# A change to a kernel

A Trainium2 kernel in raw Bass. Each change is traced through the code before it is run; then its result is given, and at the end why.

## The inputs

From the reference program:

~~~python
kernel_name = 'mk_audio_tower_d1_tok_audfeat768_r4_b19ad9'
~~~

The reference program's inputs, by name, type and shape:

~~~text
x: float32 [32, 125, 192]
L0_tok_w: float32 [192, 1]
L0_tok_b: float32 [1]
L0_attn_w_qkv: float32 [576, 192]
L0_attn_b_qkv: float32 [576]
L0_attn_w_proj: float32 [192, 192]
L0_attn_b_proj: float32 [192]
L0_attn_sw_qkv: float32 [576]
L0_attn_sw_proj: float32 [192]
L0_attn_s_a1: float32 [1]
L0_attn_s_attn: float32 [1]
L0_attn_s_a2: float32 [1]
L0_attn_s_a3: float32 [1]
L0_ffn_scale: float32 [192]
L0_ffn_gate_w: float32 [16, 192]
L0_ffn_gate_b: float32 [16]
L0_ffn_w1: float32 [16, 192, 384]
L0_ffn_b1: float32 [16, 384]
L0_ffn_w2: float32 [16, 192, 192]
L0_ffn_b2: float32 [16, 192]
~~~

## The kernel

This version passes the check below. Parts that the changes do not touch are left out, as marked.

~~~python
from contextlib import ExitStack
import numpy as np
import concourse.bass as bass
from concourse import mybir
ALU = mybir.AluOpType
ACT = mybir.ActivationFunctionType
AX = mybir.AxisListType.X
F32 = mybir.dt.float32
F16 = mybir.dt.float16
BF16 = mybir.dt.bfloat16
I8 = mybir.dt.int8
I16 = mybir.dt.int16
I32 = mybir.dt.int32
U16 = mybir.dt.uint16
B, N, C = 32, 125, 192
KEEP = 88
H, DH = 12, 16
E, FF = 16, 192
T = B * KEEP
TT = T // 128
NQ = B // 4
NT = 3 * NQ
MAIN = 96
TAIL = 32
HC = 3
CA, CB = 128, C - 128
STEP = 256
TOPK = 4
REGION = T
NBLK = E * REGION // STEP
ROWS = 128 * NT
FILL = 1024
NFILL = -(-(NBLK + 1) * STEP // FILL)
NS = T * TOPK // STEP + E - 1
UNROLL = 8
ROW = 2 * C + 16
OUTSIDE = 65536
XS = 16.0
WS = 64.0
LN_EPS = 1e-5
C0 = 0.35815147
SPREAD = 112
G7 = 7.0 / (1.0 + float(np.exp(-1.702 * 7.0)))
TINY = 2.0 ** -60
NEG = -3.0e38
POS = 3.0e38
RATIO_M = float(np.float32((4.0 / 3.0) * (1.0 - 2.0 ** -9) * (1.0 + 2.0 ** -20))) * 2.0 ** 112
def audio_tower(nc, x, tok_w, tok_b, w_qkv, b_qkv, w_proj, b_proj, sw_qkv, sw_proj, s_a1, s_attn,
                s_a2, s_a3, ffn_scale, gate_w, gate_b, w1, b1, w2, b2, out):
    ctx = ExitStack()
    with ctx:
        def sb(name, shape, dt):
            return ctx.enter_context(nc.sbuf_tensor(name, shape, dt))
        def pb(name, shape, dt):
            return ctx.enter_context(nc.psum_tensor(name, shape, dt))
        def sem(name):
            return ctx.enter_context(nc.semaphore(name))
        out_rows = out.rearrange("b n c -> (b n) c")
        region = nc.dram_tensor("region", (NFILL * FILL // STEP, STEP, ROW), I16, kind="Internal").ap()
        region_rows = region.rearrange("k p c -> (k p) c")
        y_dram = nc.dram_tensor("expert_rows", (ROWS * TOPK, C), F32, kind="Internal").ap()
# ... lines 62 to 64 left out
        def carve(shape, dt, size):
            count = int(np.prod(shape)) * size
            words = (count + 3) // 4
            view = arena[:, used[0]:used[0] + words].bitcast(dt) if dt != F32 else arena[:, used[0]:used[0] + words]
            used[0] += words
            if len(shape) == 2:
                return view.rearrange("p (a b) -> p a b", a=shape[0])
            if len(shape) == 3:
                return view.rearrange("p (a b c) -> p a b c", a=shape[0], b=shape[1])
            return view
# ... lines 75 to 113 left out
        WA = sb("WA", [128, 768 + C], F16)
        WD = sb("WD", [128, 768 + C], F16)
# ... lines 116 to 177 left out
        dest = [sb(f"dest{i}", [128, 2], I32) for i in range(8)]
        rk = [sb(f"rk{i}", [128, 2], F32) for i in range(2)]
        rkj = [sb(f"rkj{i}", [128, 2, 4], F32) for i in range(2)]
        extra = sb("extra", [128, 3 * E], F32)
        stb = sb("stb", [128, NT, 6], F32)
        best = sb("best", [128, 3, 8], F32)
        keep4 = sb("keep4", [128, 3, 8], F32)
        keyv = sb("keyv", [128, 3, E], F32)
        slots = [sb(f"slots{i}", [128, 3, TOPK], I32) for i in range(3)]
        newton = sb("newton", [128, 2, 3], F32)
        first_slot = sb("first_slot", [128, E], F16)
        W4 = sb("W4", [128, NT, TOPK], F32)
        wsum = sb("wsum", [128, NT], F32)
        wrec = sb("wrec", [128, NT], F32)
        idt = sb("idt", [128, NT], F32)
        lowi = sb("lowi", [128, 128], F16)
        ones_h = sb("ones_h", [128, 128], F16)
        valid = sb("valid", [128, 3], F32)
        bad = sb("bad", [128, 3], F32)
        pcol = sb("pcol", [128, 4], F32)
        ebase = sb("ebase", [128, E], F32)
        eidx = sb("eidx", [128, E], F32)
        ones_e = sb("ones_e", [128, E], F32)
        cnt = sb("cnt", [128, E], F32)
        nbi = sb("nbi", [128, 2, E], I32)
        nbf = sb("nbf", [128, E], F32)
        ends = [sb(f"ends{i}", [128, 2 * E], F32) for i in range(2)]
        ejunk = sb("ejunk", [128, 3, E], F32)
        tv = sb("tv", [128, 12], F32)
        tdiag = sb("tdiag", [128, 2, 64], F16)
        tabi = sb("tabi", [128, 2, 80], I32)
        own = sb("own", [128, 64, 2], F32)
        packf = sb("packf", [128, 16, 4], F32)
        packh = sb("packh", [128, 16], F32)
        packi = sb("packi", [128, 8, 2], I32)
        packw = sb("packw", [128, 10], I32)
        digits = sb("digits", [128, 4], F32)
        pS = pb("pS", [128, 4, 512], F32)
        pP = pb("pP", [128, 2, 1024], BF16)
        pO = pb("pO", [128, 512], F32)
        pX = pb("pX", [128, 512], F32)
        proj_ps = pP[:, 1, 512:896].bitcast(F32)
        s_all = pS[:, :, 0:HC * KEEP]
        u_all = S_u[:, :, :].rearrange("p (j c) m -> p j (c m)", j=4)
        xsel_ps = [pS[:, 2 * i:2 * i + 2, :].rearrange("p b (t c) -> p (b t) c", t=2)[:, 0:3, 0:C] for i in range(2)]
        bc_ps = [pO[:, 0:4 * N].rearrange("p (b n) -> p b n", b=4), pX[:, 0:4 * N].rearrange("p (b n) -> p b n", b=4)]
        wT_ps = [pP[:, i, :].bitcast(F16) for i in range(2)]
        wpT_ps = pS[:, 3, :].bitcast(BF16)[:, 0:HC * C].rearrange("p (c n) -> p c n", c=HC)
        xT_ps = pX[:, 0:C].bitcast(F16).rearrange("p (k n) -> p k n", k=3)
        v_ps = pX[0:MAIN, 0:2 * C].rearrange("p (b c) -> p b c", b=2)
        first_ps = [pX] + [pS[:, j, :] for j in range(4)] + [pO]
        v_first = [bank[0:MAIN, 0:2 * C].rearrange("p (b c) -> p b c", b=2) for bank in (pX, pS[:, 0, :])]
        rT_ps = [pX[:, 0:C * m].bitcast(F16).rearrange("p (k n) -> p k n", k=3) for m in (2, 1)]
        expert_ps = pX[:, 0:3 * E].rearrange("p (i e) -> p i e", i=3)
        cnt_ps = pP[:, 0, :].bitcast(F32)[:, 0:E]
        tab_ps = pP[:, 1, :].bitcast(F32)[:, 0:2 * 64].rearrange("p (v t) -> p v t", v=2)
        hidG = [pS[:, i, 0:STEP] for i in range(2)]
        hidL = [pS[:, 2 + i, 0:STEP] for i in range(2)]
        hidC = [pP[:, i, :].bitcast(F32)[:, 0:STEP] for i in range(2)]
        y_ps = pX[:, 0:2 * C].rearrange("p (j c) -> p j c", j=2)
        tp_ps = pO[:, 0:3 * STEP // 2].bitcast(F16).rearrange("p (k n) -> p k n", k=3)
        names = """tok_loaded small_loaded pads_zeroed nat_loaded nat8 nat_wide zeroed wt_ps wt_done consts
            iota_ready masks_ready
            scored score_ready diag_ready bcast tied ranked picked gathered evac_x stat_a stat_b var1 root1
            norm1 high1 low1 pool_steps xT_tail xr_filled xr_drained qk_cast v_8 v_cast
            scores_ready u_ready max_ready w_ready g_ready rho_ready pow_ready sq_ready e_ready
            sum_ready sum1_ready ln_ready y_ready ratio_ready rb_ready p_ready pT_ready pTs_ready o_ready
            o8_ready oq_ready proj_ready pr_a pr_b resid stats2
            dve_chain root2 var2 ssq2 base_ready norm2 high2 low2 tT_drained ter_copied coeffs
            spread log_ready root_ready
            stage_scaled bias_scaled stage_high stage_low extra_loaded extra_scaled extra_high extra_low extra_zero
            rows_zeroed route_consts masked gsub_ready exp_ready slots_ready
            counted tabs_spread table_cols tabs_ready own_ready weights_ready
            tp_filled tp_drained h_ready l_done gs_ready a_ready hi_ready lo_ready lot_ready ave_ready te_copied mm2_done y_out dest_ready
            tails_zeroed rk_done combined out_stored""".split()
        s = {n: sem(n) for n in names}
        row_sent = [sem(f"row_sent{i}") for i in range(3)]
        step_loaded = [sem(f"step_loaded{i}") for i in range(4)]
        y_sent = [sem(f"y_sent{i}") for i in range(4)]
        y_loaded = [sem(f"y_loaded{i}") for i in range(NQ)]
        x_loaded = [sem(f"x_loaded{i}") for i in range(4)]
        stage_loaded = [sem(f"stage_loaded{i}") for i in range(2)]
        K_UQ, K_X, K_IX, K_GB, K_C, K_NB2, K_KK, K_CO, K_TINY = range(9)
        def k(col):
            return kf[:, col:col + 1]
        def low_halves(eng, pairs, full, done):
            eng.tensor_tensor(pairs[:, :, C:256], full[:, :, CA:C], pairs[:, :, CA:C], ALU.subtract).then_inc(done, 1)
            eng.tensor_tensor(pairs[:, :, 256:384], full[:, :, 0:CA], pairs[:, :, 0:CA], ALU.subtract).then_inc(done, 1)
        LAST = NT + 6
        def quad_at(st, phase):
            q = (st - phase) // 3
            return q if (st - phase) % 3 == 0 and 0 <= q < NQ else None
        COEFFS, NORM, TURN, GATE, RANK, SEND = 5, 6, 7, 7, 8, 9
        TAILQ = NQ - 2
        def fill_order():
            order = []
            for st in range(LAST):
                i, nxt = st % 3, st // 3 + 1 < NQ
                if nxt:
                    order += [(st, "qk", 1)] if i == 1 else [(st, "v", 0)] if i == 2 else [(st, "x", 0), (st, "x", 1)]
                    order += [(st, "qk", 2), (st, "qk", 3)] if i == 1 else []
                if nxt and i != 1:
                    order += [(st, "x", 2)] if i == 0 else [(st, "v", 1)]
                if quad_at(st, RANK) is not None:
                    order += [("rank", quad_at(st, RANK))]
                if quad_at(st, TURN) is not None:
                    order += [("rows", quad_at(st, TURN), m) for m in range(2)]
                if nxt and i == 1:
                    order += [(st, "qk", 4)]
                if quad_at(st, GATE) is not None:
                    order += [("gate", quad_at(st, GATE))]
                if nxt and i < 2:
                    order += [(st, "qk", 5 * i)]
            return {name: 11 + n for n, name in enumerate(order)}
        FILLS = fill_order()
        def fill(*name):
            return FILLS[name]
        def sends(st):
            return SENDS[st]
        SENDS, queue = [], []
        for st in range(LAST):
            if st <= NT and quad_at(st, SEND) is not None:
                queue += [(quad_at(st, SEND), n) for n in range(3 * TOPK)]
            if st > NT and quad_at(st, RANK) is not None:
                queue += [(quad_at(st, RANK), n) for n in range(3 * TOPK)]
            room = 5 if st == NT else len(queue) if st > NT else (1, 4, 7)[st % 3]
            SENDS.append(queue[:room])
            del queue[:room]
        def tile_slots(eng, slot):
            for st in range(LAST):
                slot(st, st, st // 3)
        COLUMNS = ((0, FF, 0), (FF + CA, 2 * FF, FF), (FF, FF + CA, 2 * CA))
        def step_slots(eng, begin, slot):
            last = NS // UNROLL
            for st in range(2 * UNROLL):
                if st % UNROLL == 0:
                    begin(st // UNROLL)
                slot(st, st, st // UNROLL)
            with eng.Fori(2, last) as it:
                begin(it)
                for u in range(UNROLL):
                    slot(2 * UNROLL + u, it * UNROLL + u, it)
            for st in range(UNROLL * last, NS + 7):
                if st % UNROLL == 0:
                    begin(st // UNROLL)
                slot(st, st, st // UNROLL)
        ROUTE_CONSTS = 38
        def active(st, lag):
            return lag <= st < NS + lag
        block = ctx.enter_context(nc.Block())
        @block.sync
        def _(sp):
            def small(dst, src):
                sp.dma_start(dst, src, allow_slow_non_contiguous=True).then_inc(s["small_loaded"], 16)
            sp.dma_start(wtok[:, :], tok_w.rearrange("c o -> (o c)").partition_broadcast(N)).then_inc(s["tok_loaded"], 16)
            for g in range(4):
                for lo, hi in ((0, SPREAD), (SPREAD, N)):
                    sp.dma_start(x_in[lo:hi, 8 * g:8 * g + 8, :],
                                 x[8 * g:8 * g + 8, lo:hi].rearrange("b n c -> n b c")).then_inc(x_loaded[g], 16)
            for col, v in enumerate((tok_b, s_a1, s_attn, s_a2, s_a3)):
                small(sc[:, col:col + 1], v.partition_broadcast(128))
            sp.dma_start(w_nat, w_qkv.rearrange("(j p) c -> p j c", p=MAIN)).then_inc(s["nat_loaded"], 16)
            sp.dma_start(wp_nat, w_proj.rearrange("(j p) c -> p j c", p=MAIN)).then_inc(s["nat_loaded"], 16)
            small(sw_n[:, 0:6], sw_qkv.rearrange("(j p) -> p j", p=MAIN))
            small(sw_n[:, 6:8], sw_proj.rearrange("(j p) -> p j", p=MAIN))
            small(vA[:, :], sw_qkv[2 * C:3 * C].partition_broadcast(128))
            small(vB[:, :], b_qkv[2 * C:3 * C].partition_broadcast(128))
            small(pA[:, :], sw_proj.partition_broadcast(128))
            small(pB[:, :], b_proj.partition_broadcast(128))
            small(fs[0:CA, 0:1], ffn_scale[0:CA].unsqueeze(1))
            for p in (0, 64):
                small(fs[p:p + CB, 1:2], ffn_scale[CA:C].unsqueeze(1))
            sp.wait_ge(s["pads_zeroed"], 2)
            for j in range(4):
                for dst, src in ((qkA, sw_qkv), (qkB, b_qkv)):
                    small(dst[32 * j:32 * j + DH, :],
                          src[0:2 * C].rearrange("(c j d) -> j d c", j=4, d=DH)[j])
            sp.wait_ge(s["extra_zero"], 1)
            gT = gate_w.rearrange("e c -> c e")
            for dst, src in ((extra[:, 0:E], gT[0:CA]), (extra[0:CB, E:2 * E], gT[CA:C]),
                             (extra[64:64 + CB, E:2 * E], gT[CA:C]),
                             (extra[64:65, 2 * E:3 * E], gate_b.partition_broadcast(1)),
                             (extra[96:97, 2 * E:3 * E], gate_b.partition_broadcast(1))):
                sp.dma_start(dst, src, allow_slow_non_contiguous=True).then_inc(s["extra_loaded"], 16)
            def load_pair(r, e):
                st, two = stage_in[r], bass.ds(e, 2)
                loads = [(st[:, :, 0:384], w1[two, 0:CA, :]), (st[:, :, 768:960], w2[two, 0:CA, :])]
                for p in (0, 64):
                    loads += [(st[p:p + CB, :, 384:768], w1[two, CA:C, :]), (st[p:p + CB, :, 960:1152], w2[two, CA:C, :])]
                for dst, src in loads:
                    sp.dma_start(dst, src.rearrange("e k f -> k e f")).then_inc(stage_loaded[r], 16)
                for p in (64, 96):
                    sp.dma_start(st[p:p + 1, :, 1152:1536], b1[two, :].unsqueeze(0)).then_inc(stage_loaded[r], 16)
                    sp.dma_start(st[p:p + 1, :, 1536:1728], b2[two, :].unsqueeze(0)).then_inc(stage_loaded[r], 16)
            sp.wait_ge(s["zeroed"], 8)
            def fill_rows(f):
                sp.dma_start(region_rows[FILL * f:FILL * f + FILL].rearrange("(p j) c -> p j c", p=128),
                             zrow[:, 0:ROW].unsqueeze(1).broadcast_to([128, FILL // 128, ROW])).then_inc(s["rows_zeroed"], 16)
            zwide = zrow[:, 0:2 * C].bitcast(F32).unsqueeze(1)
            y_rows = y_dram.rearrange("(q i p r) c -> i q p r c", i=3, p=128, r=TOPK)
            for dst in [y_rows[i, :, KEEP:MAIN] for i in range(3)] + [y_rows[2, :, MAIN + KEEP - 2 * TAIL:128]]:
                sp.dma_start(dst.rearrange("q p r c -> q (p r) c"),
                             zwide[0:NQ].broadcast_to([NQ, 8 * TOPK, C])).then_inc(s["rows_zeroed"], 16)
            for m in range(2):
                load_pair(m, 2 * m)
            sp.wait_ge(s["route_consts"], ROUTE_CONSTS)
            for m in range(2, E // 2 + 1):
                for f in range(*((0, 24) if m == 2 else (24, 34) if m == 3 else (34, NFILL) if m == 4 else (0, 0))):
                    fill_rows(f)
                if m < E // 2:
                    sp.wait_ge(s["stage_low"], 12 * (m - 1))
                    load_pair(m % 2, 2 * m)
            for r in range(3):
                sp.wait_ge(row_sent[r], 16 * 12 * len(range(r, NQ, 3)))
            sp.wait_ge(s["tabs_ready"], 1)
            def load_step(st, p, it):
                b = st % 4
                if st >= NS:
                    return
                k = sp.value_load(tabi[0:1, 1, bass.ds(p + 8, 1)], min_val=0, max_val=NBLK)
                if st >= 4:
                    sp.wait_ge(s["tp_filled"], p - 3)
                    sp.wait_ge(s["dest_ready"], p - 3)
                sp.dma_start(xb[b], region[bass.ds(k, 1)].rearrange("o (j p) c -> p (o j) c", p=128)).then_inc(step_loaded[b], 16)
            step_slots(sp, lambda it: None, load_step)
            for b in range(4):
                sp.wait_ge(y_sent[b], 32 * ((NS + 3 - b) // 4))
            for n in range(NT):
                sp.dma_start(ybuf[n], y_tiles[n]).then_inc(y_loaded[n // 3], 16)
            sp.wait_ge(s["out_stored"], 16 * 3 * NQ)
        @block.gpsimd
        def _(pool):
            pool.memset(qkA[:, :], 0.0).then_inc(s["pads_zeroed"], 1)
            pool.memset(qkB[:, :], 0.0).then_inc(s["pads_zeroed"], 1)
            pool.memset(extra[:, :], 0.0).then_inc(s["extra_zero"], 1)
            for t in (idf, idh, idb):
                pool.memset(t[:, :], 0.0).then_inc(s["iota_ready"], 1)
            pool.memset(ones[:, :], 1.0).then_inc(s["iota_ready"], 1)
            pool.memset(lower[:, :], 1.0).then_inc(s["iota_ready"], 1)
            pool.wait_ge(s["iota_ready"], 5)
            for t in (idf, idh, idb):
                pool.affine_select(out=t[:, :], in_=t[:, :], compare_op=ALU.not_equal, fill=1.0, base=0,
                                   pattern=[[-1, 128]], channel_multiplier=1).then_inc(s["masks_ready"], 1)
            pool.affine_select(out=lower[:, :], in_=lower[:, :], compare_op=ALU.is_gt, fill=0.0, base=0,
                               pattern=[[-1, N]], channel_multiplier=1).then_inc(s["masks_ready"], 1)
            pool.iota(iota[:, :], [[1, MAIN]], base=0, channel_multiplier=0,
                      allow_small_or_imprecise_dtypes=True).then_inc(s["masks_ready"], 1)
            for t in (WA[:, :], WD[:, :], zrow[:, :], stage_in[0][:, :, 1152:1728], stage_in[1][:, :, 1152:1728], vq[0][:, :, :, :], vq[1][:, :, :, :], wp_wide):
                pool.memset(t, 0.0).then_inc(s["zeroed"], 1)
            def low_extra():
                pool.wait_ge(s["extra_high"], 3)
                for done, (dst, a, b) in enumerate(((gws[:, 1, :], extra[:, 0:E], gws[:, 0, :]),
                                                    (gws[0:CB, 3, :], extra[0:CB, E:2 * E], gws[0:CB, 2, :]),
                                                    (gws[96:128, 3, :], extra[96:128, 2 * E:3 * E], gws[96:128, 3, :]))):
                    pool.wait_ge(s["extra_low"], done)
                    pool.tensor_tensor(dst, a, b, ALU.subtract).then_inc(s["extra_low"], 1)
            def low_pair(m, e, r, first, issued):
                st, two = stage_in[r], bass.ds(e, 2)
                pool.wait_ge(s["stage_high"], m * 8 + 8)
                parts = [(slice(0, 128), 0, w1s, a, b - a, to) for a, b, to in COLUMNS]
                parts += [(slice(0, CB), 2, w1s, 384 + a, b - a, to) for a, b, to in COLUMNS]
                parts += [(slice(0, 128), 0, w2s, 768, C, 0), (slice(0, CB), 2, w2s, 960, C, 0)]
                parts += [(slice(96, 128), 3, w1s, 1152 + a, b - a, to) for a, b, to in COLUMNS]
                parts += [(slice(96, 128), 3, w2s, 1536, C, 0)]
                for done, (rows, kind, ws, at, width, to) in enumerate(parts):
                    if done or not first:
                        pool.wait_ge(s["stage_low"], m * 12 + done)
                    if done == 8:
                        for ring, count in enumerate(issued):
                            if count:
                                pool.wait_ge(row_sent[ring], 16 * count)
                    pool.tensor_tensor(ws[rows, min(kind + 1, 3), two, to:to + width], st[rows, :, at:at + width],
                                       ws[rows, kind, two, to:to + width], ALU.subtract).then_inc(s["stage_low"], 1)
                pool.wait_ge(s["stage_low"], m * 12 + 12)
            def pick_tokens(g):
                if g >= 2:
                    pool.wait_ge(s["gathered"], g - 1)
                for j in range(4):
                    b = 4 * g + j
                    pool.wait_ge(s["ranked"], b + 1)
                    pool.tensor_scalar(pick[g % 2][:, j, :], iota[:, :], rank[:, b:b + 1], None,
                                       ALU.is_equal).then_inc(s["picked"], 1)
            pool.memset(lowi[:, :], 1.0).then_inc(s["route_consts"], 1)
            pool.memset(ones_h[:, :], 1.0).then_inc(s["route_consts"], 1)
            pool.memset(ones_e[:, :], 1.0).then_inc(s["route_consts"], 1)
            pool.memset(keep4[:, :, 4:8], NEG).then_inc(s["route_consts"], 1)
            pool.iota(idt[:, :], [[128, NT]], base=0, channel_multiplier=1,
                      allow_small_or_imprecise_dtypes=True).then_inc(s["route_consts"], 1)
            pool.iota(pcol[:, 0:4], [[0, 4]], base=0, channel_multiplier=1,
                      allow_small_or_imprecise_dtypes=True).then_inc(s["route_consts"], 1)
            pool.iota(ebase[:, :], [[REGION, E]], base=0, channel_multiplier=0,
                      allow_small_or_imprecise_dtypes=True).then_inc(s["route_consts"], 1)
            pool.iota(eidx[:, :], [[1, E]], base=1, channel_multiplier=0,
                      allow_small_or_imprecise_dtypes=True).then_inc(s["route_consts"], 1)
            pool.iota(first_slot[:, :], [[REGION // 128, E]], base=0, channel_multiplier=0,
                      allow_small_or_imprecise_dtypes=True).then_inc(s["route_consts"], 1)
            pool.wait_ge(s["route_consts"], 9)
            for t in [tEr] + tEb + avE:
                pool.memset(t[64:128, :], 0.0).then_inc(s["route_consts"], 1)
            pool.wait_ge(s["route_consts"], 18)
            pool.affine_select(out=lowi[:, :], in_=lowi[:, :], compare_op=ALU.is_ge, fill=0.0, base=0,
                               pattern=[[1, 128]], channel_multiplier=-1).then_inc(s["route_consts"], 1)
            routed = [18]
            for t, v in [(buf, XS) for buf in [tEr] + tEb] + [(buf, XS * WS) for buf in avE]:
                for row in (64, 96):
                    routed[0] += 1
                    pool.wait_ge(s["route_consts"], routed[0])
                    pool.memset(t[row:row + 1, :], v).then_inc(s["route_consts"], 1)
            pool.wait_ge(s["route_consts"], ROUTE_CONSTS - 1)
            pool.memset(zrow[:, 2 * C + 8:ROW].bitcast(F32), float(OUTSIDE // TOPK)).then_inc(s["route_consts"], 1)
            pool.wait_ge(s["route_consts"], ROUTE_CONSTS)
            pool.wait_ge(s["zeroed"], 8)
            pool.wait_ge(s["masks_ready"], 5)
            pool.wait_ge(s["score_ready"], 1)
            for g in range(NQ + 3):
                if g < NQ:
                    if g >= 4:
                        pool.wait_ge(s["bcast"], g - 3)
                    pool.tensor_tensor(diag[g % 4], idf[0:N, 0:N].unsqueeze(1).broadcast_to([N, 4, N]),
                                       scoreb[:, 4 * g:4 * g + 4].unsqueeze(2).broadcast_to([N, 4, N]),
                                       ALU.mult).then_inc(s["diag_ready"], 1)
                if g >= 3:
                    pick_tokens(g - 3)
                if g == 4:
                    low_extra()
                    pool.wait_ge(s["extra_low"], 3)
            def low_x(q):
                pool.wait_ge(s["norm1"], 3 * q + 3)
                pool.wait_ge(s["high1"], q + 1)
                low_halves(pool, xw, xn, s["low1"])
            def settled():
                pool.sem_inc(s["pool_steps"], 1)
            def cast_qk(st, r, c):
                pool.wait_ge(s["xr_drained"], fill(st if c else st - 1, "qk", c) + 1)
                settled()
                pool.tensor_copy((qT, kT)[c // HC][r][:, c % HC, :], qk8[:, c, :]).then_inc(s["qk_cast"], 1)
            def low_rows(q):
                pool.wait_ge(s["high2"], q + 1)
                low_halves(pool, rows[q % 3], tn, s["low2"])
            def send_row(q, n):
                i, m = n // TOPK, n % TOPK
                pool.wait_ge(s["slots_ready"], q + 1)
                pool.wait_ge(s["low2"], 2 * q + 2)
                pool.indirect_dma_start(region_rows, bass.IndirectOffsetOnAxis(ap=slots[q % 3][:, i, m:m + 1], axis=0),
                                        rows[q % 3][:, i, :].bitcast(I16), None, bounds_check=E * REGION - 1,
                                        oob_is_err=False).then_inc(row_sent[q % 3], 16)
            def cast_v(q, r, h):
                pool.wait_ge(s["v_8"], 2 * q + (h + 1))
                settled()
                for b in range(2):
                    pool.tensor_copy(vq[r][:, 2 * h + b, :, 0:DH],
                                     v8[0:MAIN, 2 * h + b, :].rearrange("p (h d) -> p h d", d=DH)).then_inc(s["v_cast"], 1)
            low_x(0)
            low_x(1)
            def slot(st, n, q):
                i, rn = st % 3, (st // 3 + 1) % 2
                pending = list(sends(st))
                if quad_at(st, TURN) is not None and quad_at(st, TURN) < TAILQ:
                    low_rows(quad_at(st, TURN))
                if st == NT:
                    for q_, n_ in pending[:2]:
                        send_row(q_, n_)
                    del pending[:2]
                if 2 <= st <= NT + 1:
                    pool.wait_ge(s["o8_ready"], n - 1)
                    if st >= 3:
                        pool.wait_ge(s["proj_ready"], n - 2)
                    settled()
                    pool.tensor_copy(oq[:, :], o8[:, :]).then_inc(s["oq_ready"], 1)
                if i == 0 and st < NT:
                    low_pair(q, q * 2, st // 3 % 2, st == 0,
                             [sum(q_ % 3 == ring for t in range(st) for q_, _ in sends(t)) for ring in range(3)])
                if pending and pending[0] == (0, 0):
                    pool.wait_ge(s["rows_zeroed"], 16 * NFILL + 64)
                if st // 3 + 1 < NQ:
                    if i == 1:
                        for c in range(2 * HC):
                            cast_qk(st, rn, c)
                            if pending:
                                send_row(*pending.pop(0))
                    if i == 2:
                        cast_v(q + 1, rn, 0)
                        cast_v(q + 1, rn, 1)
                if i == 2 and st // 3 + 2 < NQ:
                    low_x(q + 2)
                for q_, n_ in pending:
                    send_row(q_, n_)
            tile_slots(pool, slot)
            for r in range(3):
                pool.wait_ge(row_sent[r], 16 * 12 * len(range(r, NQ, 3)))
            for buf in act_f:
                pool.memset(buf[CB:128, 1, :], 0.0).then_inc(s["tails_zeroed"], 1)
            def send_rows(st, p, it):
                b = (st - 7) % 4
                if active(st, 7):
                    pool.wait_ge(s["y_out"], p - 6)
                    pool.wait_ge(s["dest_ready"], p - 6)
                    settled()
                    for j in range(2):
                        pool.indirect_dma_start(y_dram, bass.IndirectOffsetOnAxis(ap=dest[(st - 7) % 8][:, j:j + 1], axis=0),
                                                ysb[b][:, j, :], None, bounds_check=ROWS * TOPK - 1,
                                                oob_is_err=False).then_inc(y_sent[b], 16)
            step_slots(pool, lambda it: None, send_rows)
        @block.scalar
        def _(act):
            act.wait_ge(s["zeroed"], 8)
            act.wait_ge(s["nat8"], 8)
            act.activation(w_wide[:, :, 0:C], w_i8, ACT.Copy).then_inc(s["nat_wide"], 1)
            act.activation(w_wide[:, :, C:256], w_i8[:, :, CA:C], ACT.Copy).then_inc(s["nat_wide"], 1)
            for j in range(2):
                act.activation(wp_wide[:, j, :, 0:DH], wp_i8[:, j, :].rearrange("p (h d) -> p h d", d=DH),
                               ACT.Copy).then_inc(s["nat_wide"], 1)
            act.wait_ge(s["wt_ps"], 3)
            for dst, src in ((WA, wT_ps[0]), (WD, wT_ps[1])):
                act.activation(dst[:, 0:768].rearrange("p (g d) -> p g d", d=32)[:, :, 0:DH],
                               src[:, 0:2 * C].rearrange("p (g d) -> p g d", d=DH), ACT.Copy).then_inc(s["wt_done"], 1)
                act.activation(dst[:, 768:768 + C], src[:, 2 * C:3 * C], ACT.Copy).then_inc(s["wt_done"], 1)
            act.activation(WpT[:, :, :], wpT_ps, ACT.Copy).then_inc(s["wt_done"], 1)
            def high_extra():
                act.wait_ge(s["extra_scaled"], 1)
                for dst, src in ((gws[:, 0, :], extra[:, 0:E]), (gws[:, 2, :], extra[:, E:2 * E]),
                                 (gws[64:128, 3, :], extra[64:128, 2 * E:3 * E])):
                    act.activation(dst, src, ACT.Copy).then_inc(s["extra_high"], 1)
            def scale_bias(loaded, r):
                st = stage_in[r]
                act.wait_ge(stage_loaded[r], loaded)
                act.activation(st[64:128, :, 1152:1344], st[64:128, :, 1152:1344], ACT.Copy, scale=WS)
                act.activation(st[64:128, :, 1536:1728], st[64:128, :, 1536:1728], ACT.Copy, scale=WS)
                act.activation(st[64:128, :, 1344:1536], st[64:128, :, 1344:1536], ACT.Identity, scale=WS,
                               bias=one_ws[64:128, :]).then_inc(s["bias_scaled"], 1)
                act.activation(st[:, :, 768:1152], st[:, :, 768:1152], ACT.Copy, scale=WS)
            def scale_w1(r):
                st = stage_in[r]
                for h in range(2):
                    act.activation(st[:, :, 384 * h:384 * h + 384], st[:, :, 384 * h:384 * h + 384], ACT.Identity,
                                   scale=fs[:, h:h + 1]).then_inc(s["stage_scaled"], 1)
            def high_bias(m, e, r):
                act.wait_ge(s["bias_scaled"], m + 1)
                for a, b, to in COLUMNS:
                    act.activation(w1s[64:128, 3, bass.ds(e, 2), to:to + b - a], stage_in[r][64:128, :, 1152 + a:1152 + b],
                                   ACT.Copy).then_inc(s["stage_high"], 1)
                act.activation(w2s[64:128, 3, bass.ds(e, 2), :], stage_in[r][64:128, :, 1536:1728],
                               ACT.Copy).then_inc(s["stage_high"], 1)
                act.wait_ge(s["stage_scaled"], m * 2 + 2)
                act.activation(w2s[:, 0:4:2, bass.ds(e, 2), :].rearrange("p k e f -> p e k f"),
                               stage_in[r][:, :, 768:1152].rearrange("p e (k f) -> p e k f", k=2),
                               ACT.Copy).then_inc(s["stage_high"], 1)
            def high_w1(e, r):
                for a, b, to in COLUMNS:
                    act.activation(w1s[:, 0:4:2, bass.ds(e, 2), to:to + b - a].rearrange("p k e f -> p e k f"),
                                   stage_in[r][:, :, 0:768].rearrange("p e (k f) -> p e k f", k=2)[:, :, :, a:b],
                                   ACT.Copy).then_inc(s["stage_high"], 1)
            for q in range(NQ):
                act.wait_ge(s["gathered"], q + 1)
                act.activation(xsel[:, 3 * q:3 * q + 3, :], xsel_ps[q % 2], ACT.Copy).then_inc(s["evac_x"], 1)
                if q == 0:
                    high_extra()
                if q == 1:
                    act.wait_ge(s["consts"], 1)
                    scale_bias(160, 0)
                    scale_w1(0)
                if q == 2:
                    high_bias(0, 0, 0)
                    high_w1(0, 0)
            act.wait_ge(s["var1"], 1)
            act.activation(rs[:, 1, :], rs[:, 0, :], ACT.Sqrt).then_inc(s["root1"], 1)
            def high_x(q):
                act.wait_ge(s["norm1"], 3 * q + 3)
                act.activation(xw[:, :, 0:C], xn[:, :, :], ACT.Copy).then_inc(s["high1"], 1)
            def quant_qk(q, c, at, bank=pX):
                act.wait_ge(s["xr_filled"], at + 1)
                if c == 0:
                    act.wait_ge(s["qk_cast"], 6 * q)
                act.activation(qk8[:, c, :], bank[:, 0:384], ACT.Identity, scale=qkA[:, c:c + 1],
                               bias=qkB[:, c:c + 1]).then_inc(s["xr_drained"], 1)
            def quant_scores(n):
                act.wait_ge(s["scores_ready"], n + 1)
                act.activation(u_all, s_all, ACT.Identity, scale=k(K_UQ)).then_inc(s["u_ready"], 1)
            def high_rows(q):
                act.wait_ge(s["norm2"], 3 * q + 3)
                if q >= 3:
                    act.wait_ge(row_sent[q % 3], 16 * 12 * (q // 3))
                act.activation(rows[q % 3][:, :, 0:C], tn[:, :, :], ACT.Copy).then_inc(s["high2"], 1)
            def last_rows(q):
                act.wait_ge(s["tT_drained"], 2 * q + 2)
                if q >= 1:
                    act.wait_ge(s["xr_filled"], fill("gate", q - 1) + 1)
                act.activation(tEr[0:CB, :], xTr[0:CB, 2, :], ACT.Copy).then_inc(s["ter_copied"], 1)
            def row_log(q):
                act.wait_ge(s["spread"], q + 1)
                act.activation(rs[:, 5, 3 * q:3 * q + 3], rs[:, 4, 3 * q:3 * q + 3], ACT.Ln).then_inc(s["log_ready"], 1)
            def row_root(q):
                act.wait_ge(s["log_ready"], q + 1)
                act.activation(rs[:, 5, 3 * q:3 * q + 3], rs[:, 5, 3 * q:3 * q + 3], ACT.Exp,
                               scale=-0.5).then_inc(s["root_ready"], 1)
            def exp_gates(q):
                act.wait_ge(s["gsub_ready"], q + 1)
                act.activation(gates[q][:, :, :], gates[q][:, :, :], ACT.Exp, scale=1.0 / (XS * WS)).then_inc(s["exp_ready"], 1)
            def base_rows(n):
                act.activation(xsel[:, n, :], xsel[:, n, :], ACT.Identity, scale=rs[:, 1, n:n + 1],
                               bias=rs[:, 0, n:n + 1]).then_inc(s["base_ready"], 1)
            act.wait_ge(s["consts"], 1)
            high_x(0)
            for c in range(6):
                quant_qk(0, c, 3 + c, first_ps[c])
            high_x(1)
            quant_scores(0)
            def slot(st, n, q):
                i, nxt = st % 3, st // 3 + 1 < NQ
                if st < NT:
                    act.wait_ge(s["w_ready"], n + 1)
                    act.wait_ge(s["pow_ready"], n)
# ... lines 690 to 802 left out
        def _(dve):
            chain = [0]
            def link(ins):
                chain[0] += 1
                ins.then_inc(s["dve_chain"], 1)
                dve.wait_ge(s["dve_chain"], chain[0])
# ... lines 809 to 877 left out
            def stats_x(q):
                dve.wait_ge(s["evac_x"], q + 1)
                for i in range(3):
                    n = 3 * q + i
                    if n >= 3:
                        dve.wait_ge(s["stat_b"], n - 2)
                    dve.bn_stats(st6[:, i, :], xsel[:, n, :]).then_inc(s["stat_a"], 1)
                for i in range(3):
                    n = 3 * q + i
                    dve.wait_ge(s["stat_a"], n + 1)
                    dve.bn_aggr(mv[:, n, :], st6[:, i, :]).then_inc(s["stat_b"], 1)
# ... lines 889 to 914 left out
            def norm_x(q):
                for i in range(3):
                    if i == 0:
                        dve.wait_ge(s["low1"], 2 * q)
                    dve.tensor_scalar(xn[:, i, :], xsel[:, 3 * q + i, :], mv[:, 3 * q + i, 0:1],
                                      rs[:, 3, bass.ds(3 * q + i, 1)], ALU.subtract, ALU.mult).then_inc(s["norm1"], 1)
            def evac_xT(i, at):
                dve.wait_ge(s["xr_filled"], at + 1)
                dve.tensor_copy(xT[:, :, 3 * MAIN + TAIL * i:3 * MAIN + TAIL * (i + 1)], xT_ps[:, :, MAIN:128]).then_inc(s["xT_tail"], 1)
                dve.tensor_copy(xT[:, :, MAIN * i:MAIN * i + MAIN], xT_ps[:, :, 0:MAIN]).then_inc(s["xr_drained"], 1)
            def scale_v(q, h, at, bank=v_ps):
                dve.wait_ge(s["xr_filled"], at + 1)
                dve.wait_ge(s["v_8"], 2 * q + h)
                dve.tensor_tensor(vacc[0:MAIN], bank, vA[0:MAIN, :].unsqueeze(1).broadcast_to([MAIN, 2, C]),
                                  ALU.mult).then_inc(s["xr_drained"], 1)
            def quant_v(q, h, at):
                dve.wait_ge(s["xr_drained"], at + 1)
                if q:
                    dve.wait_ge(s["v_cast"], 4 * q + (2 * h - 2))
                dve.tensor_tensor(v8[0:MAIN, 2 * h:2 * h + 2, :], vacc[0:MAIN],
                                  vB[0:MAIN, :].unsqueeze(1).broadcast_to([MAIN, 2, C]), ALU.add).then_inc(s["v_8"], 1)
# ... lines 936 to 950 left out
            def row_coeffs(q):
                dve.wait_ge(s["stats2"], 3 * q + 3)
                for n in range(3 * q, 3 * q + 3):
                    ins = dve.bn_aggr(mv2[:, n, :], stb[:, n, :])
                link(ins)
                dve.tensor_scalar(rs[:, 4, 3 * q:3 * q + 3], mv2[:, 3 * q:3 * q + 3, 1], 1.0 + LN_EPS, LN_EPS * LN_EPS,
                                  ALU.mult, ALU.add).then_inc(s["spread"], 1)
            def norm_rows(q):
                cols = slice(3 * q, 3 * q + 3)
                dve.wait_ge(s["root_ready"], q + 1)
                link(dve.tensor_tensor(newton[:, 0, :], rs[:, 5, cols], rs[:, 5, cols], ALU.mult))
                link(dve.scalar_tensor_tensor(newton[:, 1, :], newton[:, 0, :], -0.5 * XS, rs[:, 4, cols], ALU.mult, ALU.mult))
                link(dve.scalar_tensor_tensor(rs[:, 5, cols], newton[:, 1, :], 1.5 * XS, rs[:, 5, cols], ALU.add, ALU.mult))
                dve.wait_ge(s["low2"], 2 * q)
                for i in range(3):
                    n = 3 * q + i
                    dve.tensor_scalar(tn[:, i, :], xsel[:, n, :], mv2[:, n, 0:1], rs[:, 5, n:n + 1], ALU.subtract,
                                      ALU.mult).then_inc(s["norm2"], 1)
            def low_tail(q):
                dve.wait_ge(s["high2"], q + 1)
                low_halves(dve, rows[q % 3], tn, s["low2"])
            def evac_rT(q, m):
                dve.wait_ge(s["xr_filled"], fill("rows", q, m) + 1)
                if q >= 1:
                    dve.wait_ge(s["ter_copied"], q)
                dst = xTr[:, :, 0:256] if m == 0 else xTr[:, :, 256:384]
                dve.tensor_copy(dst, rT_ps[m]).then_inc(s["xr_drained"], 1)
                if m == 1:
                    dve.wait_ge(s["xr_drained"], fill("rows", q, m) + 1)
                    dve.sem_inc(s["tT_drained"], 2)
# ... lines 981 to 1013 left out
            def order_experts(q):
                tiles = range(3 * q, 3 * q + 3)
                dve.wait_ge(s["masked"], q + 1)
                link(dve.tensor_tensor(ekey[:, 3 * q:3 * q + 3, :], masks[:, 3 * q:3 * q + 3, :],
                                       eidx[:, :].unsqueeze(1).broadcast_to([128, 3, E]), ALU.mult))
                for n in tiles:
                    ins = dve.max(order8[:, n, :], ekey[:, n, :])
                link(ins)
            def weigh(q):
                tiles = range(3 * q, 3 * q + 3)
                for i, n in enumerate(tiles):
                    ins = dve.tensor_tensor(hits[:, TOPK * i:TOPK * i + TOPK, :], ekey[:, n:n + 1, :].broadcast_to([128, TOPK, E]),
                                            order8[:, n, 0:TOPK].unsqueeze(2).broadcast_to([128, TOPK, E]), ALU.is_equal)
                link(ins)
                dve.wait_ge(s["exp_ready"], q + 1)
                for i in range(3):
                    ins = dve.tensor_tensor(hits[:, TOPK * i:TOPK * i + TOPK, :], hits[:, TOPK * i:TOPK * i + TOPK, :],
                                            gates[q][:, i:i + 1, :].broadcast_to([128, TOPK, E]), ALU.mult)
                link(ins)
                link(dve.tensor_reduce(W4[:, 3 * q:3 * q + 3, :].rearrange("p n r -> p (n r)"), hits[:, :, :], AX, ALU.add))
            def base_coeffs():
                dve.tensor_scalar(rs[:, 0, :], mv2[:, :, 1], LN_EPS, None, ALU.add).then_inc(s["var2"], 1)
                dve.wait_ge(s["root2"], 1)
                link(dve.reciprocal(rs[:, 2, :], rs[:, 1, :]))
                link(dve.scalar_tensor_tensor(rs[:, 0, :], mv2[:, :, 0], -1.0, rs[:, 2, :], ALU.mult, ALU.mult))
                dve.tensor_scalar(rs[:, 1, :], rs[:, 2, :], 1.0, None, ALU.add).then_inc(s["coeffs"], 1)
# ... lines 1040 to 1230 left out
            for q in range(NQ):
                for m in range(TOPK):
                    for i in range(3):
                        n = 3 * q + i
                        if m == 0:
                            dve.wait_ge(y_loaded[q], 48)
                        else:
                            dve.wait_ge(s["combined"], TOPK * 3 * q + 3 * m - 2 + i)
                        dve.scalar_tensor_tensor(xsel[:, n, :], ybuf[n][:, C * m:C * m + C], W4[:, n, m:m + 1], xsel[:, n, :],
                                                 ALU.mult, ALU.add).then_inc(s["combined"], 1)
        @block.tensor
        def _(pe):
            pe.wait_ge(s["masks_ready"], 5)
            def gather(g):
                pe.wait_ge(s["picked"], 4 * g + 4)
                if g >= 2:
                    pe.wait_ge(s["evac_x"], g - 1)
                for i in range(3):
                    pe.matmul(xsel_ps[g % 2][0:MAIN, i, :], pick[g % 2][:, i, :], x_in[:, 4 * g + i, :],
                              start=True, stop=True)
                    ins = pe.matmul(xsel_ps[g % 2][MAIN:128, i, :], pick[g % 2][:, 3, TAIL * i:TAIL * i + TAIL],
                                    x_in[:, 4 * g + 3, :], start=True, stop=True)
                ins.then_inc(s["gathered"], 1)
# ... lines 1254 to 1279 left out
            def transpose_x(i, at):
                pe.wait_ge(s["xr_drained"], at)
                src = xw[:, i, :]
                pe.transpose(xT_ps[:, 0, :], src[:, 0:CA], idh[:, :])
                pe.transpose(xT_ps[:, 1, :], src[:, 256:384], idh[:, :])
                pe.transpose(xT_ps[:, 2, :], src[:, CA:CA + 128], idh[:, :]).then_inc(s["xr_filled"], 1)
            def project_qk(q, c, at, bank=pX):
                pe.wait_ge(s["xr_drained"], at)
                pe.wait_ge(s["xT_tail"], 3 * q + 3)
                for kind, W in enumerate((WA, WA, WD)):
                    ins = pe.matmul(bank[:, 0:384], W[:, 128 * c:128 * c + 128], xT[:, kind, :],
                                    start=kind == 0, stop=kind == 2)
                ins.then_inc(s["xr_filled"], 1)
            def project_v(q, h, at, bank=v_ps):
                pe.wait_ge(s["xr_drained"], at)
                for b in range(2):
                    i = 2 * h + b
                    for kind, W in enumerate((WA, WA, WD)):
                        ins = pe.matmul(bank[:, b, :], xT[:, kind, MAIN * i:MAIN * i + MAIN], W[:, 768:768 + C], start=kind == 0, stop=kind == 2)
                ins.then_inc(s["xr_filled"], 1)
            def scores(n, Q, i, r):
                pe.wait_ge(s["qk_cast"], 6 * Q + 6)
                pe.wait_ge(s["u_ready"], n)
                for c in range(HC):
                    for rows, at, m, b in ((slice(0, MAIN), MAIN * i, MAIN, i),
                                           (slice(MAIN, 128), 3 * MAIN + TAIL * i, TAIL, 3)):
                        for j in range(4):
                            blk = slice(32 * j, 32 * j + 32)
                            ins = pe.matmul(pS[rows, j, KEEP * c:KEEP * c + KEEP], qT[r][blk, c, at:at + m],
                                            kT[r][blk, c, MAIN * b:MAIN * b + KEEP], start=True, stop=True)
                ins.then_inc(s["scores_ready"], 1)
# ... lines 1311 to 1320 left out
            def turn_rows(q, m):
                pe.wait_ge(s["low2"], 2 * q + 2)
                pe.wait_ge(s["xr_drained"], fill("rows", q, m))
                for i in ((0, 1), (2,))[m]:
                    src, cols = rows[q % 3][:, i, :], slice(128 * (i % 2), 128 * (i % 2) + 128)
                    for kind, lo in enumerate((0, 2 * CA, CA)):
                        ins = pe.transpose(rT_ps[m][:, kind, cols], src[:, lo:lo + 128], idh[:, :])
                ins.then_inc(s["xr_filled"], 1)
# ... lines 1329 to 1342 left out
                def times(n):
                    return masks[:, n:n + 1, :].broadcast_to([128, 3, E])
# ... lines 1345 to 1354 left out
            def count_rows():
                pe.wait_ge(s["pTs_ready"], 2 * NT)
                pe.matmul(cnt_ps, ones_h[:, :], first_slot[:, :], start=True, stop=False)
                for n in range(NT):
                    ins = pe.matmul(cnt_ps, ones_h[:, :], masks[:, n, :], start=False, stop=n == NT - 1)
                ins.then_inc(s["counted"], 1)
            def slot(st, n, q):
# ... lines 1362 to 1366 left out
                if st < NT - 1:
                    Q = q if (st + 1) % 3 else q + 1
# ... lines 1369 to 1400 left out
                if 2 <= st <= NT + 1:
                    pe.wait_ge(s["oq_ready"], n - 1)
                    if st >= 3:
                        pe.wait_ge(s["pr_a"], n - 2)
                    pe.wait_ge(s["pTs_ready"], 2 * n if st <= NT else 2 * NT)
                    for c in range(HC):
                        ins = pe.matmul(proj_ps, oq[:, 128 * c:128 * c + 128], WpT[:, c, :],
                                        start=c == 0, stop=c == HC - 1)
                    ins.then_inc(s["proj_ready"], 1)
                if 1 <= st <= NT:
                    ip, rp = (st - 1) % 3, ((st - 1) // 3) % 2
                    pe.wait_ge(s["pTs_ready"], 2 * n)
                    qp = q if st % 3 else q - 1
                    pe.wait_ge(s["v_cast"], 4 * qp + 4)
                    if st >= 2:
# ... lines 1416 to 1431 left out
            pe.wait_ge(s["pr_a"], NT)
            pe.wait_ge(s["xr_drained"], 11 + len(FILLS))
            pe.wait_ge(s["table_cols"], 1)
            pe.matmul(tab_ps, ones_h[:, :], tdiag[:, :, :], start=True, stop=True).then_inc(s["tabs_spread"], 1)
# ... lines 1436 to 1439 left out
            def load_experts(it):
                _, values = nc.values_load_multi_w_load_instructions(
                    packw[0:1, bass.ds(it, 2)], [mybir.EngineType.PE],
                    skip_runtime_bounds_check_because="each of the eight fields of four bits is cut out before it is used")
                words[:] = values
            def expert(u, lag):
                word, field = (words[1], u - lag) if u >= lag else (words[0], u - lag + UNROLL)
                return (word >> (4 * field)) & (E - 1)
            def products(st, p, it):
# ... lines 1449 to 1488 left out
_INS = ['x', 'L0_tok_w', 'L0_tok_b', 'L0_attn_w_qkv', 'L0_attn_b_qkv', 'L0_attn_w_proj', 'L0_attn_b_proj',
        'L0_attn_sw_qkv', 'L0_attn_sw_proj', 'L0_attn_s_a1', 'L0_attn_s_attn', 'L0_attn_s_a2', 'L0_attn_s_a3',
        'L0_ffn_scale', 'L0_ffn_gate_w', 'L0_ffn_gate_b', 'L0_ffn_w1', 'L0_ffn_b1', 'L0_ffn_w2', 'L0_ffn_b2']
_OUTS = [((B, KEEP, C), 'float32')]
def kernel(**inputs):
# ... lines 1494 to 1499 left out
    for name in _INS:
        a = _np.ascontiguousarray(inputs[name])
        arrays[f"in_{name}_dram"] = a
        args.append(nc.dram_tensor(f"in_{name}_dram", a.shape, _mybir.dt.from_np(a.dtype), kind="ExternalInput").ap())
    for i, (shape, dtype) in enumerate(_OUTS):
        dt = _mybir.dt.from_np(_np.dtype(dtype))
        args.append(nc.dram_tensor(f"out_{i}_dram", shape, dt, kind="ExternalOutput").ap())
    audio_tower(nc, *args)
    r = _run(nc, [arrays], core_ids=[0])
    got = tuple(r.results[0][f"out_{i}_dram"] for i in range(len(_OUTS)))
    return got[0]
~~~

## The check

Each version is built for the chip and then run in the instruction-level simulator with its race detector on. The run must end, and the outputs must be finite and agree with the reference within bounds. A version can fail by a data race, a semaphore race, a deadlock, NaN or inf, wrong values, a read of memory that it has not written, or a refusal by the build. The simulator fills memory that was never written with NaN and refuses most reads of bytes that still belong to an earlier tile.

## Change 1, to the kernel above

~~~diff
--- before.py
+++ after.py
@@ -300,7 +300,7 @@
                 queue += [(quad_at(st, SEND), n) for n in range(3 * TOPK)]
             if st > NT and quad_at(st, RANK) is not None:
                 queue += [(quad_at(st, RANK), n) for n in range(3 * TOPK)]
-            room = 5 if st == NT else len(queue) if st > NT else (1, 4, 7)[st % 3]
+            room = 5 if st == NT else len(queue) if st > NT else (3, 3, 6)[st % 3]
             SENDS.append(queue[:room])
             del queue[:room]
         def tile_slots(eng, slot):
@@ -532,12 +532,16 @@
             def slot(st, n, q):
                 i, rn = st % 3, (st // 3 + 1) % 2
                 pending = list(sends(st))
+                def send(count):
+                    for q_, n_ in pending[:count]:
+                        send_row(q_, n_)
+                    del pending[:count]
+                if pending and pending[0] == (0, 0):
+                    pool.wait_ge(s["rows_zeroed"], 16 * NFILL + 64)
                 if quad_at(st, TURN) is not None and quad_at(st, TURN) < TAILQ:
                     low_rows(quad_at(st, TURN))
-                if st == NT:
-                    for q_, n_ in pending[:2]:
-                        send_row(q_, n_)
-                    del pending[:2]
+                if st <= NT:
+                    send((3, 0, 3)[i] if st < NT else 2)
                 if 2 <= st <= NT + 1:
                     pool.wait_ge(s["o8_ready"], n - 1)
                     if st >= 3:
@@ -547,21 +551,20 @@
                 if i == 0 and st < NT:
                     low_pair(q, q * 2, st // 3 % 2, st == 0,
                              [sum(q_ % 3 == ring for t in range(st) for q_, _ in sends(t)) for ring in range(3)])
-                if pending and pending[0] == (0, 0):
-                    pool.wait_ge(s["rows_zeroed"], 16 * NFILL + 64)
                 if st // 3 + 1 < NQ:
                     if i == 1:
                         for c in range(2 * HC):
                             cast_qk(st, rn, c)
-                            if pending:
-                                send_row(*pending.pop(0))
+                            if 1 <= c <= 3:
+                                send(1)
                     if i == 2:
+                        send(1)
                         cast_v(q + 1, rn, 0)
                         cast_v(q + 1, rn, 1)
+                        send(1)
                 if i == 2 and st // 3 + 2 < NQ:
                     low_x(q + 2)
-                for q_, n_ in pending:
-                    send_row(q_, n_)
+                send(len(pending))
             tile_slots(pool, slot)
             for r in range(3):
                 pool.wait_ge(row_sent[r], 16 * 12 * len(range(r, NQ, 3)))
~~~

### Trace

**1. The hunks.**
- H1: the `room` triple in `SENDS` goes from (1, 4, 7) to (3, 3, 6). It touches which `(q, n)` sends fall in which slot.
- H2: a helper `send(count)` is added to the Pool `slot`. The `rows_zeroed` wait moves to the slot's start. Three sends are issued at the start of slots with i = 0 and i = 2, none with i = 1, two at st == NT. It touches `row_sent[0..2]`, `slots[0..2]`, `rows[0..2]`, `region`.
- H3: the old `rows_zeroed` wait is removed. Sends are placed after c = 1, 2, 3 of `cast_qk`, around `cast_v`, and the remainder at the end.

**2. The schedule by hand.** T = 32·88 = 2816, NQ = 8, NT = 24, LAST = 30. `quad_at(st, 9)` gives q = 0 at st = 9, up to q = 5 at st = 24.
- st = 9: 12 queued, room 3, sends (0,0..2).
- st = 10: room 3, sends (0,3..5).
- st = 11: room 6, sends (0,6..11); the queue is empty.
- st = 12 begins quad 1 the same way. The sum 3 + 3 + 6 = 12 matches the old 1 + 4 + 7.
- st = 24: room 5, (5,0..4). st = 25: the other 7. st = 26 (q = 6) and st = 29 (q = 7): 12 each.

Every quad still gets 12 sends in order, so totals such as `16 * 12 * len(range(r, NQ, 3))` hold.

**3. Does the new body issue each pending send exactly once?**
- st = 9: `send(3)` empties it.
- st = 10: start `send(0)`; c = 1, 2, 3 take one each.
- st = 11: 3 at the start, 1 before `cast_v`, 1 after, 1 at the end.
- st = 22: 22//3 + 1 = 8 is not < 8, so all 3 go at the end.
- st = 24: 2 at the start, 3 at the end. st = 25: `st <= NT` is false, 7 at the end.

`del pending[:count]` works in place on the list the closure holds. `send` on an empty list does nothing. Nothing is lost or doubled.

**4. The moved `rows_zeroed` wait: can Sync finish the zeroing without Pool's slot 9?** NBLK = 16·2816/256 = 176 and NFILL = ceil(177·256/1024) = 45. The total is 45·16 + 4·16 = 784, equal to `16 * NFILL + 64`. Fills 34..44 are issued at m = 4, after Sync passed `sp.wait_ge(s["stage_low"], 24)` at m = 3 and loaded a pair. `stage_low` reaches 24 in `low_pair` of Pool slot 3; the wait for 36 comes after the fills. Pool slot 9 begins after slots 3 and 6, so the wait is satisfiable. It still stands before the first send (0,0), now issued at slot 9's start.

**5. `low_pair`: the `issued` list counts `for t in range(st)`, but three sends of slot st itself now go out before it. Can the wait be met by the wrong increments?**
- Before, all sends issued at that point were counted. Now at st = 18 the first three of quad 3 are on ring 0, and the wait is `row_sent[0] >= 192` with 15 DMAs issued.
- The Trainium skill warns that two DMAs in flight on one semaphore can let a threshold pass early.
- `send_row(3, 0)` waits `low2 >= 8`. Its producer, `low_rows(3)`, waits `high2 >= 4`, and `high_rows(3)` has `act.wait_ge(row_sent[0], 16 * 12 * 1)` before its activation. Thus increment 193 cannot be posted before 192 has been reached by the first twelve.
- Pool itself also waited `row_sent[0] >= 192` in `low_pair` at st = 12, when exactly 12 were issued on that ring.
- At st = 21 quad 4 uses ring 1 with count 12, already waited at st = 15. Ring 0 is at 24, all issued, exact: 384.
- At st = 9, 12 and 15 the current ring's count is 0 and `if count` skips it.

At i = 0 every count is a multiple of 12, so the current ring's threshold is an already settled value. The three uncounted DMAs cannot satisfy it in anyone's place.

**6. Do those three uncounted DMAs race with anything in `low_pair`?** `low_pair` writes `w1s` and `w2s`; the DMAs read `rows`, `slots` and write `region`. These are disjoint. The DMA count outstanding at that wait rises from at most 12 to 15; that is not a doubling.

**7. Reuse of `rows[q % 3]` and `slots[q % 3]`.** `high_rows(q)` waits for `16 * 12 * (q // 3)` on the ring, which is all earlier sends of that ring; per-quad totals are unchanged. `low_rows(q)` and `turn_rows(q, m)` follow through `high2` and `low2`. At the time `high_rows(q)` waits, no send of quad q can be issued, since those need `low2` of q. The writer of `slots` lies in the left-out `find_slots`, and its reuse wait is unseen; its count would be of the same totals.

**8. Can the early send at i = 0 deadlock?** Only a quad's first send can block: it waits `slots_ready >= q + 1` and `low2 >= 2q + 2`. It formerly stood at the end of slot 3q + 9, after the `oq` copy and `low_pair`; now it stands before both.
- `low2`: Pool's own `low_rows(q)` at TURN, st = 3q + 7, two slots earlier.
- `slots_ready`: from Vector after the rank fill of st = 3q + 8. That fill sits after (st, "v", 0/1) in `fill_order`; `scale_v`/`quant_v` need `v_cast` only from earlier quads, which Pool supplied at an earlier i = 2 slot.
- If Vector reached `find_slots` only after a `proj_ready` wait of slot 3q + 9, there would be a cycle through `oq_ready`. Vector's `slot` is left out.
- The printed evidence: the passing version already sends (5,0) and (5,1) at st = 24 = 3·5 + 9 before `pool.wait_ge(s["o8_ready"], n - 1)` and the `oq` copy. So quad 5's slots become ready without Pool's work in that slot.
- The i = 0 slots 9 to 18 additionally have x fills and ("qk", 0). The x fills need `low1` from `low_x(q + 2)`, done at the end of the preceding i = 2 slot (slot 8 does quad 4, used at slot 9). The qk fill needs `qk_cast` from an earlier i = 1 slot. Neither needs Pool's current slot.

No printed cycle appears; a special case for st = 24 in the unseen slot remains the residual risk.

**9. i = 1 and i = 2 slots.** The quad's waits were already passed by its first send on the same in-order Pool queue, so `send(3)` before the `oq` copy at i = 2 delays but cannot block. `cast_v` and `low_x` read and write buffers unrelated to `rows`. `settled()` still stands directly before each copy it guarded.

**10. Other readers of the schedule.** `sends(st)` as printed is used only by the Pool slot and `issued`. The waits before the step phase are on full totals. No new operand, buffer or engine is introduced, so no legality question arises.

**11. Weighing.** The riskiest place is the early first send of each quad at i = 0, closed as far as printed by the st = 24 precedent and by the fill dependencies. The second is the stale `issued` count, closed by `act.wait_ge(row_sent[q % 3], 16 * 12 * (q // 3))` before any further send of that ring. The forecast is a pass, with deadlock as the leading alternative and a semaphore race behind it.

Verdict before the run: it passes the check (chance of passing: 76 in 100).

### Result

The version failed with a data race.

~~~text
RaceCondition: Serialization hazard (Pool instruction with Q7 core 6 reading SBUF partitions 96-111 then Pool instruction with Q7 core 0 reading SBUF partitions 96-111): the earlier instruction completes at semaphore $214 >= 48 and engine Pool has only waited for $214 >= 0 when the current instruction issues; two Q7 cores both reading, or both writing, the same 16 SBUF partitions at the same time can corrupt data and hang the Pool engine (seen on trn2 hardware). Make the Pool engine wait for the earlier instruction's completion before it issues the current one.
Earlier instruction:
I-1160 :  PL DMACopy out=[dt.int16@region_set:[[400, 46080], [1, 400]]] in=[dt.int16@arena_set+10368:[[12288, 128], [1, 400]], dt.int32@slots0_set+2:[[12, 128], [1, 1]], R[Pool_val_45055_1158]] queue=qPoolDynamic mode=Copy oob_is_err=False cce_op=AluOpType.bypass single_packet=False ant_dge_precooked=False  update:S[row_sent0]+=16
Current instruction:
I-1183 :  PL TensorTensor wait:S[stage_low]>=44 out=[dt.float16@w1s_set+2380032:[[24576, 32], [384, 2], [1, 192]]] in=[dt.float32@stage1_set+332928:[[3456, 32], [1728, 2], [1, 192]], dt.float16@w1s_set+2380032:[[24576, 32], [384, 2], [1, 192]]] op=AluOpType.subtract  update:S[stage_low]++1
~~~

## Trying a fix

The message pairs a DMA reading `slots0` column 2, send (0,2), with a `low_pair` subtraction at `stage_low` 44 = 3·12 + 8: slot 9, part 8, whose rows are `slice(96, 128)`. Counted from partition 96, core 0 reads 96-111; for the DMA core 6 does. The third send completes at `row_sent0` 48, yet Pool has waited only for 0. `send((3, 0, 3)[i] if st < NT else 2)` now issues (0,0..2) before `low_pair`, while `issued` stops at `range(st)`, so `if count` skips the wait at `done == 8`. The same slip leaves three sends uncounted in slots 12, 15, 18 and 21. A repair can count them. `range(st + 1)` is exact, since at i = 0 the room is 3 and `send(3)` empties it; the early sends stay.

~~~diff
--- before.py
+++ after.py
@@ -551,5 +551,5 @@
                 if i == 0 and st < NT:
                     low_pair(q, q * 2, st // 3 % 2, st == 0,
-                             [sum(q_ % 3 == ring for t in range(st) for q_, _ in sends(t)) for ring in range(3)])
+                             [sum(q_ % 3 == ring for t in range(st + 1) for q_, _ in sends(t)) for ring in range(3)])
                 if st // 3 + 1 < NQ:
                     if i == 1:
~~~

Slot 9 now waits for 48 on ring 0 before part 8, slot 18 for 240, and slots 12, 15 and 21 likewise for every issued send. The wait is met by the DMAs alone, and later increments on a ring are issued by Pool after it, so neither deadlock nor an early count is expected. The run already passed quad 0's early send. A left-out wait in a later quad's `find_slots`, or a second fault hidden so far, remains the risk. Chance of passing: 90 in 100.

The patched version passed the check.

The pass bears out the missing count and shows that the early sends, with `range(st + 1)`, bring no deadlock or semaphore race in the check; the patched version was not run on a chip. It cures the fault and adds no more order than that needs. The change stays whole, but the three early sends can no longer overlap `low_pair` from part 8 on. No other printed place needs mending.

## Why change 1 failed

A Pool compute instruction counts its Q7 cores from its operand's start partition, so by the message's rule an earlier send, whose cores read these partitions, must have completed before an offset operand is read. Before the change no send of slot st preceded `low_pair`, so `for t in range(st)` counted every send issued by then. By that rule, seen on trn2 hardware, a chip may corrupt data or hang (not run).

The trace in hindsight. Step 5 stopped short and step 6 went wrong. Step 5 found the deciding fact, "the current ring's count is 0 and `if count` skips it", with three sends already issued, but asked only whether other increments could meet the threshold early. What the wait protects was never asked.

Step 6 then closed on memory: `w1s` and `w2s` against `rows`, `slots` and `region`, "These are disjoint". It assumed that disjoint buffers need no order on one engine. The printed code pointed elsewhere: the `row_sent` wait stands only at `done == 8`, and index 8 of `parts` is the first `slice(96, 128)` after three, three and two entries starting at partition 0. A wait for DMA completion before the first offset operand, with no shared buffer, guards the cores.

Step 11 inherits this by calling the stale count closed through a semaphore argument. The deadlock and semaphore race that it feared did not appear: the patched version keeps the early sends and passed.

To carry over. When Pool-issued DMAs move ahead of a Pool compute instruction whose operands start at a nonzero partition, check that the completion wait before it counts every DMA now issued earlier that reads or writes the same partitions through another core, even where the buffers are disjoint.
